# Second-layer attention: the tensor engine's score matmuls for the next and the current batch regrouped, with matching moves in the vector engine's order

A Trainium2 kernel in raw Bass, reviewed for correctness before it was run.

## The reference

~~~python
import numpy as np
import jax
import jax.numpy as jnp
def _softmax(x, axis=-1):
    return jax.nn.softmax(x, axis=axis)
def _gelu(x):
    return jax.nn.gelu(x, approximate=True)
def _silu(x):
    return jax.nn.silu(x)
def _sigmoid(x):
    return jax.nn.sigmoid(x)
def _layernorm(x, axis=-1, eps=1e-05):
    m = jnp.mean(x, axis=axis, keepdims=True)
    v = jnp.var(x, axis=axis, keepdims=True)
    return (x - m) / jnp.sqrt(v + eps)
def _scatter_add(tgt, idx, src, axis=0):
    return tgt.at[idx].add(src)
def _segment_sum(src, seg, n):
    return jax.ops.segment_sum(src, seg, n)
kernel_name = 'mk_seq_postln_d2_jaxref_r8_ccbb4c'
def setup_inputs(seed: int=0):
    np.random.seed(seed)
    _w = jnp.asarray
    def _L0_attn_setup():
        import jax, jax.numpy as jnp
        import numpy as np
        D_MODEL, D_K, D_V, N_HEADS = (128, 64, 64, 16)
        BATCH, N_CTX = (2, 256)
        def half_causal_allowed(n):
            i = jnp.arange(n)[:, None]
            j = jnp.arange(n)[None, :]
            top = (i < n // 2) & (j < n // 2)
            bot = (i >= n // 2) & (j <= i)
            return top | bot
        key = jax.random.key(seed)
        ks = jax.random.split(key, 8)
        s_in = 1.0 / np.sqrt(D_MODEL)
        s_out = 1.0 / np.sqrt(D_V * N_HEADS)
        return {'x': jax.random.normal(ks[0], (BATCH, N_CTX, D_MODEL), jnp.float32), 'Wq': jax.random.uniform(ks[1], (D_MODEL, D_K * N_HEADS), jnp.float32, -s_in, s_in), 'bq': jax.random.uniform(ks[2], (D_K * N_HEADS,), jnp.float32, -s_in, s_in), 'Wk': jax.random.uniform(ks[3], (D_MODEL, D_K * N_HEADS), jnp.float32, -s_in, s_in), 'bk': jax.random.uniform(ks[4], (D_K * N_HEADS,), jnp.float32, -s_in, s_in), 'Wv': jax.random.uniform(ks[5], (D_MODEL, D_V * N_HEADS), jnp.float32, -s_in, s_in), 'bv': jax.random.uniform(ks[6], (D_V * N_HEADS,), jnp.float32, -s_in, s_in), 'Wo': jax.random.uniform(ks[7], (D_V * N_HEADS, D_MODEL), jnp.float32, -s_out, s_out)}
    _L0_attn_in = _L0_attn_setup()
    def _L0_ffn_setup():
        import jax, jax.numpy as jnp
        import numpy as np
        TOP_K = 2
        NUM_EXPERTS = 8
        B, T, H, F = (4, 256, 128, 512)
        key = jax.random.key(seed)
        ks = jax.random.split(key, 6)
        s_in = 1.0 / np.sqrt(H)
        s_ff = 1.0 / np.sqrt(F)
        return {'x': jax.random.normal(ks[0], (B, T, H), dtype=jnp.float32), 'router_w': jax.random.normal(ks[1], (NUM_EXPERTS, H), dtype=jnp.float32) * s_in, 'router_b': jax.random.normal(ks[2], (NUM_EXPERTS,), dtype=jnp.float32) * 0.01, 'gate_w': jax.random.normal(ks[3], (NUM_EXPERTS, F, H), dtype=jnp.float32) * s_in, 'up_w': jax.random.normal(ks[4], (NUM_EXPERTS, F, H), dtype=jnp.float32) * s_in, 'down_w': jax.random.normal(ks[5], (NUM_EXPERTS, H, F), dtype=jnp.float32) * s_ff}
    _L0_ffn_in = _L0_ffn_setup()
    def _L1_attn_setup():
        import jax, jax.numpy as jnp
        import numpy as np
        B, T, D = (2, 256, 128)
        H = 16
        DH = D // H
        C = 128
        ROPE_BASE = 10000.0
        def _rope_cos_sin(t_len, d_head, dtype):
            inv_freq = 1.0 / ROPE_BASE ** (jnp.arange(0, d_head, 2, dtype=jnp.float32) / d_head)
            freqs = jnp.arange(t_len, dtype=jnp.float32)[:, None] * inv_freq[None, :]
            emb = jnp.concatenate([freqs, freqs], axis=-1)
            return (jnp.cos(emb).astype(dtype), jnp.sin(emb).astype(dtype))
        def _rotate_half(x):
            x1, x2 = jnp.split(x, 2, axis=-1)
            return jnp.concatenate([-x2, x1], axis=-1)
        def _apply_rope(x, cos, sin):
            return x * cos[None, None] + _rotate_half(x) * sin[None, None]
        key = jax.random.key(seed)
        ks = jax.random.split(key, 12)
        s = 0.02
        return {'x': jax.random.normal(ks[0], (B, T, D), dtype=jnp.float32), 'w_dk': jax.random.normal(ks[1], (D, C), dtype=jnp.float32) * s, 'b_dk': jnp.zeros((C,), dtype=jnp.float32), 'w_dv': jax.random.normal(ks[2], (D, C), dtype=jnp.float32) * s, 'b_dv': jnp.zeros((C,), dtype=jnp.float32), 'w_uk': jax.random.normal(ks[3], (C, D), dtype=jnp.float32) * s, 'b_uk': jnp.zeros((D,), dtype=jnp.float32), 'w_uv': jax.random.normal(ks[4], (C, D), dtype=jnp.float32) * s, 'b_uv': jnp.zeros((D,), dtype=jnp.float32), 'w_o': jax.random.normal(ks[5], (D, D), dtype=jnp.float32) * s, 'b_o': jnp.zeros((D,), dtype=jnp.float32)}
    _L1_attn_in = _L1_attn_setup()
    def _L1_ffn_setup():
        import jax, jax.numpy as jnp
        import numpy as np
        TOP_K = 2
        def gelu(x):
            return jax.nn.gelu(x, approximate=False)
        key = jax.random.key(seed)
        ks = jax.random.split(key, 6)
        B, L, D, H, E, S = (4, 256, 128, 256, 8, 2)
        sd = 0.02
        return {'x': jax.random.normal(ks[0], (B, L, D), dtype=jnp.float32), 'router_w': jax.random.normal(ks[1], (D, E), dtype=jnp.float32) * sd, 'router_b': jnp.zeros((E,), dtype=jnp.float32), 'w1': jax.random.normal(ks[2], (E, D, H), dtype=jnp.float32) * sd, 'b1': jnp.zeros((E, H), dtype=jnp.float32), 'w2': jax.random.normal(ks[3], (E, H, D), dtype=jnp.float32) * sd, 'b2': jnp.zeros((E, D), dtype=jnp.float32), 'sw1': jax.random.normal(ks[4], (S, D, H), dtype=jnp.float32) * sd, 'sb1': jnp.zeros((S, H), dtype=jnp.float32), 'sw2': jax.random.normal(ks[5], (S, H, D), dtype=jnp.float32) * sd, 'sb2': jnp.zeros((S, D), dtype=jnp.float32)}
    _L1_ffn_in = _L1_ffn_setup()
    _d = {'L0_attn_x': _L0_attn_in['x'], 'L0_attn_Wq': _L0_attn_in['Wq'], 'L0_attn_bq': _L0_attn_in['bq'], 'L0_attn_Wk': _L0_attn_in['Wk'], 'L0_attn_bk': _L0_attn_in['bk'], 'L0_attn_Wv': _L0_attn_in['Wv'], 'L0_attn_bv': _L0_attn_in['bv'], 'L0_attn_Wo': _L0_attn_in['Wo'], 'L0_ffn_router_w': _L0_ffn_in['router_w'], 'L0_ffn_router_b': _L0_ffn_in['router_b'], 'L0_ffn_gate_w': _L0_ffn_in['gate_w'], 'L0_ffn_up_w': _L0_ffn_in['up_w'], 'L0_ffn_down_w': _L0_ffn_in['down_w'], 'L1_attn_w_dk': _L1_attn_in['w_dk'], 'L1_attn_b_dk': _L1_attn_in['b_dk'], 'L1_attn_w_dv': _L1_attn_in['w_dv'], 'L1_attn_b_dv': _L1_attn_in['b_dv'], 'L1_attn_w_uk': _L1_attn_in['w_uk'], 'L1_attn_b_uk': _L1_attn_in['b_uk'], 'L1_attn_w_uv': _L1_attn_in['w_uv'], 'L1_attn_b_uv': _L1_attn_in['b_uv'], 'L1_attn_w_o': _L1_attn_in['w_o'], 'L1_attn_b_o': _L1_attn_in['b_o'], 'L1_ffn_router_w': _L1_ffn_in['router_w'], 'L1_ffn_router_b': _L1_ffn_in['router_b'], 'L1_ffn_w1': _L1_ffn_in['w1'], 'L1_ffn_b1': _L1_ffn_in['b1'], 'L1_ffn_w2': _L1_ffn_in['w2'], 'L1_ffn_b2': _L1_ffn_in['b2'], 'L1_ffn_sw1': _L1_ffn_in['sw1'], 'L1_ffn_sb1': _L1_ffn_in['sb1'], 'L1_ffn_sw2': _L1_ffn_in['sw2'], 'L1_ffn_sb2': _L1_ffn_in['sb2']}
    _x0 = _d['L0_attn_x']
    _d['L0_attn_x'] = jax.random.normal(jax.random.fold_in(jax.random.key(seed), 1), (16, 256, 128), dtype=_x0.dtype)
    del _x0
    return _d
def reference(L0_attn_x, L0_attn_Wq, L0_attn_bq, L0_attn_Wk, L0_attn_bk, L0_attn_Wv, L0_attn_bv, L0_attn_Wo, L0_ffn_router_w, L0_ffn_router_b, L0_ffn_gate_w, L0_ffn_up_w, L0_ffn_down_w, L1_attn_w_dk, L1_attn_b_dk, L1_attn_w_dv, L1_attn_b_dv, L1_attn_w_uk, L1_attn_b_uk, L1_attn_w_uv, L1_attn_b_uv, L1_attn_w_o, L1_attn_b_o, L1_ffn_router_w, L1_ffn_router_b, L1_ffn_w1, L1_ffn_b1, L1_ffn_w2, L1_ffn_b2, L1_ffn_sw1, L1_ffn_sb1, L1_ffn_sw2, L1_ffn_sb2):
    def _L0_attn_ref(x, Wq, bq, Wk, bk, Wv, bv, Wo):
        import jax, jax.numpy as jnp
        import numpy as np
        D_MODEL, D_K, D_V, N_HEADS = (128, 64, 64, 16)
        BATCH, N_CTX = (2, 256)
        def half_causal_allowed(n):
            i = jnp.arange(n)[:, None]
            j = jnp.arange(n)[None, :]
            top = (i < n // 2) & (j < n // 2)
            bot = (i >= n // 2) & (j <= i)
            return top | bot
        b, n, _ = x.shape
        h, dk, dv = (N_HEADS, D_K, D_V)
        q = (x @ Wq + bq).reshape(b, n, h, dk).transpose(0, 2, 1, 3)
        k = (x @ Wk + bk).reshape(b, n, h, dk).transpose(0, 2, 1, 3)
        v = (x @ Wv + bv).reshape(b, n, h, dv).transpose(0, 2, 1, 3)
        scores = jnp.einsum('bhqd,bhkd->bhqk', q / jnp.sqrt(jnp.float32(dk)), k)
        allowed = half_causal_allowed(n)
        scores = jnp.where(allowed, scores, -jnp.inf)
        attn = jax.nn.softmax(scores, axis=-1)
        out = jnp.einsum('bhqk,bhkd->bhqd', attn, v)
        out = out.transpose(0, 2, 1, 3).reshape(b, n, h * dv)
        return out @ Wo
    def _L0_ffn_ref(x, router_w, router_b, gate_w, up_w, down_w):
        import jax, jax.numpy as jnp
        import numpy as np
        TOP_K = 2
        NUM_EXPERTS = 8
        B, T, H, F = (4, 256, 128, 512)
        logits = jnp.einsum('bth,eh->bte', x, router_w) + router_b
        topv, topi = jax.lax.top_k(logits, TOP_K)
        gates = jax.nn.softmax(topv, axis=-1)
        def body(acc, inputs):
            e, gw, uw, dw = inputs
            w = jnp.sum(gates * (topi == e), axis=-1)
            h = jax.nn.silu(jnp.einsum('bth,fh->btf', x, gw)) * jnp.einsum('bth,fh->btf', x, uw)
            y = jnp.einsum('btf,hf->bth', h, dw)
            return (acc + y * w[..., None], None)
        init = jnp.zeros_like(x)
        xs = (jnp.arange(NUM_EXPERTS), gate_w, up_w, down_w)
        out, _ = jax.lax.scan(body, init, xs)
        return out
    def _L1_attn_ref(x, w_dk, b_dk, w_dv, b_dv, w_uk, b_uk, w_uv, b_uv, w_o, b_o):
        import jax, jax.numpy as jnp
        import numpy as np
        B, T, D = (2, 256, 128)
        H = 16
        DH = D // H
        C = 128
        ROPE_BASE = 10000.0
        def _rope_cos_sin(t_len, d_head, dtype):
            inv_freq = 1.0 / ROPE_BASE ** (jnp.arange(0, d_head, 2, dtype=jnp.float32) / d_head)
            freqs = jnp.arange(t_len, dtype=jnp.float32)[:, None] * inv_freq[None, :]
            emb = jnp.concatenate([freqs, freqs], axis=-1)
            return (jnp.cos(emb).astype(dtype), jnp.sin(emb).astype(dtype))
        def _rotate_half(x):
            x1, x2 = jnp.split(x, 2, axis=-1)
            return jnp.concatenate([-x2, x1], axis=-1)
        def _apply_rope(x, cos, sin):
            return x * cos[None, None] + _rotate_half(x) * sin[None, None]
        Bx, Tx, Dx = x.shape
        c_k = x @ w_dk + b_dk
        c_v = x @ w_dv + b_dv
        k = c_k @ w_uk + b_uk
        v = c_v @ w_uv + b_uv
        def split_heads(t):
            return t.reshape(Bx, Tx, H, DH).transpose(0, 2, 1, 3)
        q = split_heads(x)
        k = split_heads(k)
        v = split_heads(v)
        cos, sin = _rope_cos_sin(Tx, DH, x.dtype)
        q = _apply_rope(q, cos, sin)
        k = _apply_rope(k, cos, sin)
        scale = 1.0 / np.sqrt(DH)
        attn = jnp.einsum('bhid,bhjd->bhij', q, k) * scale
        attn = jax.nn.softmax(attn, axis=-1)
        out = jnp.einsum('bhij,bhjd->bhid', attn, v)
        out = out.transpose(0, 2, 1, 3).reshape(Bx, Tx, Dx)
        return out @ w_o + b_o
    def _L1_ffn_ref(x, router_w, router_b, w1, b1, w2, b2, sw1, sb1, sw2, sb2):
        import jax, jax.numpy as jnp
        import numpy as np
        TOP_K = 2
        def gelu(x):
            return jax.nn.gelu(x, approximate=False)
        B, L, D = x.shape
        E = router_b.shape[0]
        S = sw1.shape[0]
        xf = x.reshape(-1, D)
        sh = gelu(jnp.einsum('nd,sdh->snh', xf, sw1) + sb1[:, None, :])
        shared_out = (jnp.einsum('snh,shd->nd', sh, sw2) + sb2.sum(0)) / S
        gates = xf @ router_w + router_b
        topv, topi = jax.lax.top_k(gates, TOP_K)
        probs = jax.nn.softmax(topv, axis=-1)
        comb = jnp.einsum('nke,nk->ne', jax.nn.one_hot(topi, E, dtype=xf.dtype), probs)
        h = gelu(jnp.einsum('nd,edh->enh', xf, w1) + b1[:, None, :])
        y = jnp.einsum('enh,ehd->end', h, w2) + b2[:, None, :]
        moe_out = jnp.einsum('ne,end->nd', comb, y)
        return (shared_out + moe_out).reshape(B, L, D)
    x = L0_attn_x
    x = _layernorm(x + _L0_attn_ref(x, L0_attn_Wq, L0_attn_bq, L0_attn_Wk, L0_attn_bk, L0_attn_Wv, L0_attn_bv, L0_attn_Wo), axis=-1)
    x = _layernorm(x + _L0_ffn_ref(x, L0_ffn_router_w, L0_ffn_router_b, L0_ffn_gate_w, L0_ffn_up_w, L0_ffn_down_w), axis=-1)
    x = _layernorm(x + _L1_attn_ref(x, L1_attn_w_dk, L1_attn_b_dk, L1_attn_w_dv, L1_attn_b_dv, L1_attn_w_uk, L1_attn_b_uk, L1_attn_w_uv, L1_attn_b_uv, L1_attn_w_o, L1_attn_b_o), axis=-1)
    x = _layernorm(x + _L1_ffn_ref(x, L1_ffn_router_w, L1_ffn_router_b, L1_ffn_w1, L1_ffn_b1, L1_ffn_w2, L1_ffn_b2, L1_ffn_sw1, L1_ffn_sb1, L1_ffn_sw2, L1_ffn_sb2), axis=-1)
    return x
_drawn_inputs = setup_inputs
def setup_inputs(seed=0):
    import zlib
    import numpy as np
    out = dict(_drawn_inputs(seed))
    spreads = {'L1_attn_b_dk': (0.0, 0.8),
     'L1_attn_b_dv': (0.0, 0.8),
     'L1_attn_b_uk': (0.0, 0.8),
     'L1_attn_b_uv': (0.0, 0.33),
     'L1_attn_b_o': (0.0, 0.1),
     'L1_ffn_router_b': (0.0, 0.1),
     'L1_ffn_b1': (0.0, 0.649),
     'L1_ffn_b2': (0.0, 0.1),
     'L1_ffn_sb1': (0.0, 0.681),
     'L1_ffn_sb2': (0.0, 0.1)}
    factors = {'L0_attn_bq': 5.452,
     'L0_attn_bk': 8.0,
     'L1_attn_w_dk': 8.0,
     'L1_attn_w_dv': 8.0,
     'L1_attn_w_uk': 8.0,
     'L1_attn_w_uv': 7.502}
    for name, (base, spread) in spreads.items():
        noise = np.random.default_rng([zlib.crc32(name.encode()), seed]).standard_normal(out[name].shape)
        drawn = base * np.exp(spread * noise) if base else spread * noise
        out[name] = jnp.asarray(drawn.astype(out[name].dtype))
    for name, factor in factors.items():
        out[name] = (out[name] * factor).astype(out[name].dtype)
    return out
~~~

## The kernel before

This version passed the check below.

Parts that the change does not touch are left out, as marked.

~~~python
from contextlib import ExitStack
import concourse.bass as bass
from concourse import mybir
F32 = mybir.dt.float32
F32R = mybir.dt.float32r
BF16 = mybir.dt.bfloat16
I32 = mybir.dt.int32
U32 = mybir.dt.uint32
ALU = mybir.AluOpType
ACT = mybir.ActivationFunctionType
AX = mybir.AxisListType
P = 128
B, T = 16, 256
NT = B * T
QB = T // P
GT = 512
NG = NT // GT
GB = GT // P
EPS = 1e-5
PAD = T
XC = PAD + NT
H0, DK0 = 16, 64
HP = H0 // 2
# ... lines 24 to 31 left out
LOW = 32
BAND = 24
SELW = 4 * 4 * P
MASKED = -(2.0 ** 120)
XW = P + 4
STRIDE = NT + GT
IDLE = E0 * STRIDE
BR = 2 * P
NB = 2 * NT // BR + E0 - 1
XROWS = IDLE + E0 * BR
YROWS = 2 * NT + 2 * E0 * BR + 1
TAB = NB + 1
EARLY_BLOCKS = 8
LEVELS = 3
REST = TAB - EARLY_BLOCKS - E0
NB1 = 2 * NT // BR + E0 - 1
NTL = NT // P
LATE = 3
RC = dict(iota=(0, E0), eoff=(8, E0), base=(16, E0), rb0=(24, E0), tri=(32, E0 * E0), jj=(96, TAB),
          tok=(96 + TAB, NTL), thr1=(96 + TAB + NTL, NT // BR))
RCW = 96 + TAB + NTL + NT // BR
HG = 4
NGR = H1 // HG
class Counter:
    def __init__(self, eng, sem):
        self.eng, self.sem, self.base, self.per, self.k, self.i = eng, sem, 0, 0, 0, None
    def loop(self, i, per, first=0):
        assert self.i is None
        self.base, self.k, self.i, self.per = self.base + self.k - first * per, 0, i, per
# ... lines 61 to 80 left out
def front_buffers(nc, ctx, until_rows):
    f = Shared()
    f.sems = []
    sb = lambda name, shape, dt=F32: ctx.enter_context(nc.sbuf_tensor("f_" + name, shape, dt, side="right"))
    def sem(name):
        f.sems.append(nc.alloc_semaphore("f_" + name))
        return f.sems[-1]
    f.xth, f.xtl = sb("xth", [P, XC], F32R), sb("xtl", [P, XC], F32R)
    with ExitStack() as first:
        below = lambda name, shape: first.enter_context(nc.sbuf_tensor("f_" + name, shape, F32R, side="right"))
        f.stk = [below("stk0", [P, H1 // 4, 2, T])]
    f.w1 = sb("w1", [P, E1 * W1R])
    sb = lambda name, shape, dt=F32: until_rows.enter_context(nc.sbuf_tensor("f_" + name, shape, dt, side="right"))
# ... lines 94 to 132 left out
def front_tensor(nc, pe, g):
    f = g.front
    MISC = g.psum[:, 7, :]
# ... lines 136 to 152 left out
    def stack(k, bank):
# ... lines 154 to 157 left out
        return nc.tensor.matmul(out, f.marker[:, k, :], f.one_row, start=False, stop=True)
    def first_scores(h, q, p, bank):
        rows = slice(LOW * (h % HG), LOW * (h % HG + 1))
        return nc.tensor.matmul(bank[:, q * T:(q + 1) * T], f.stk[p][rows, h // HG, 0, q * P:(q + 1) * P],
# ... lines 162 to 168 left out
def front_scalar(nc, act, g):
    f = g.front
    MISC = g.psum[:, 7, :]
# ... lines 172 to 213 left out
def front_vector(nc, dve, g, chain):
    f = g.front
    MISC = g.psum[:, 7, :]
    def rotate_first(turned, sine, signal):
        chain.done(nc.vector.tensor_tensor(sine[:], turned, f.sin[:], ALU.mult))
        dve.sem_inc(signal, 1)
# ... lines 220 to 276 left out
def attention0_routed0(nc, ctx, g, d):
    sb = lambda name, shape, dt=F32: ctx.enter_context(nc.sbuf_tensor("a0_" + name, shape, dt))
    g.sems = []
    def sem(name):
        g.sems.append(nc.alloc_semaphore("a0_" + name))
        return g.sems[-1]
    SCALE = DK0 ** -0.5
    SW = 3 * P
    PERIODS = HP // 2
    SLOTS = EARLY_BLOCKS
    FB = FB0
    HB = FB // 2
# ... lines 289 to 297 left out
    sb = lambda name, shape, dt=F32: early.enter_context(nc.sbuf_tensor("a0_" + name, shape, dt, side="right"))
# ... lines 299 to 359 left out
    S = g.psum[:, 0:4, :]
    PT = g.psum[:, 4:6, :]
    TC = S[:, 0:2, SW:SW + P]
    QK = g.psum[:, 6, :]
    VO = g.psum[:, 7, :]
    LAST = g.psum[:, 6, QB * P:2 * QB * P].rearrange("p (q n) -> p q n", q=QB)
    LOGITS = QK[:, 0:QB * E0].rearrange("p (q e) -> p q e", q=QB)
    G, U = g.psum[:, 0:2, :], g.psum[:, 2:4, :]
    Y = g.psum[:, 4, 0:BR]
    FIRST_SCORE = 29
    SCORE_BANKS = (g.psum[:, 5, :], g.psum[:, 6, :])
# ... lines 371 to 400 left out
    CONSTS = 5
    EARLY = 2 * P
    parts = (slice(0, EARLY), slice(EARLY, HP * P))
    halves = lambda a: a[:].rearrange("p (q n) -> p q n", q=QB)
    SCATTERS = 2 * QB * 16
# ... lines 406 to 414 left out
    with nc.Block(no_gpsimd_drain=True) as block:
# ... lines 416 to 491 left out
        def _(act):
# ... lines 493 to 500 left out
            def exps(p, hp, h):
                act.wait_ge(nmx_done, p + 1)
                for q in range(QB):
                    at = slice(0, P) if q == 0 else slice(P, SW)
                    last = nc.scalar.activation(prob[:, hp % 4, h, at], S[:, 2 * (hp % 2) + h, at], ACT.Exp,
                                                bias=nmx[:, hp % 4, q, h:h + 1],
                                                accum_out=lsum[:, hp % 4, h, q:q + 1])
                last.then_inc(exp_done, 1)
            def turned(p, hp):
                act.wait_ge(pt_ps, p + 1)
                nc.scalar.activation(probt[:, hp % 2], PT[:, :, 0:SW], ACT.Copy).then_inc(pt_done, 1)
# ... lines 512 to 550 left out
            def stacks1(k, bank):
                act.wait_ge(f.stack_ps, k + 1)
                nc.scalar.activation(f.stk[0][:, k].rearrange("p a t -> p (a t)"), bank, ACT.Copy).then_inc(f.stack_act, 1)
            def front_step(j):
                if j == 16:
# ... lines 556 to 794 left out
        def _(dve):
            chain = Counter(dve, dve_chain)
            LOOPED = HP + 9
# ... lines 798 to 827 left out
            def first_sums(p, hp):
                dve.wait_ge(exp_done, p * 2 + 1)
                nc.vector.reciprocal(rl[:, hp % 4, 0, :], lsum[:, hp % 4, 0, :]).then_inc(rl_done, 1)
            def normalise(p, hp):
                dve.wait_ge(exp_done, p * 2 + 2)
                chain.done(nc.vector.reciprocal(rl[:, hp % 4, 1, :], lsum[:, hp % 4, 1, :]))
                nc.vector.tensor_scalar(prob[:, hp % 4, 1, 0:P], prob[:, hp % 4, 1, 0:P], rl[:, hp % 4, 1, 0:1], None, ALU.mult)
# ... lines 835 to 994 left out
            def stacks1(k, bank):
                dve.wait_ge(f.stack_ps, k + 1)
                nc.vector.tensor_copy(f.stk[0][:, k].rearrange("p a t -> p (a t)"), bank).then_inc(f.stack_dve, 1)
            def maxima1(h, bank):
                dve.wait_ge(f.s1_ps, h + 1)
# ... lines 1000 to 1190 left out
        def _(pe):
# ... lines 1192 to 1201 left out
            def project_v(hp):
# ... lines 1203 to 1207 left out
                last.then_inc(v_ps, 1)
            def scores(hp):
                heads = [(S[:, 2 * (hp % 2) + h, :], qkt[h * DK0:(h + 1) * DK0, hp % 2, 0, :],
                          qkt[h * DK0:(h + 1) * DK0, hp % 2, 1, :]) for h in range(2)]
# ... lines 1212 to 1241 left out
            def output(n):
# ... lines 1243 to 1246 left out
                last.then_inc(y_ps, 1)
            def output_pairs(first, last):
                for hp in range(first, last):
                    for q in range(QB):
# ... lines 1251 to 1378 left out
            def period(i, u, batch):
# ... lines 1380 to 1408 left out
                if u == 0 and batch != B - 1:
                    pe.wait_ge(exp_done, s * 2 + 2)
                    pe.wait_ge(x_in, i * 16 + 32)
                    rows_to_columns(xin, xtr_ps)
                if u == 2 and batch > 0:
                    pe.wait_ge(exp_done, s * 2 + 2)
                    pe.wait_ge(nrm_done, i)
                    rows_to_columns(nrm, ntr_ps)
# ... lines 1417 to 1425 left out
                if u == 3 and batch > 0:
                    pe.wait_ge(exp_done, s * 2 + 2)
                    router(i)
                if more:
                    pe.wait_ge(qk_done, s + 3)
                    project_qk(after_hp + 1)
                if u == 1 and batch > 0:
                    pe.wait_ge(exp_done, s * 2 + 2)
                    pe.wait_ge(ot_done, s - 2)
                    output(i)
# ... lines 1436 to 1453 left out
            turn(B * HP - 2, HP - 2)
            pe.wait_ge(exp_done, B * HP * 2)
            pe.wait_ge(lg_done, B - 1)
            ranks(B - 1, S[:, 1, :])
# ... lines 1458 to 1493 left out
def routed1(nc, ctx, g, d):
    sb = lambda name, shape, dt=F32: ctx.enter_context(nc.sbuf_tensor("m1_" + name, shape, dt))
    sem = lambda name: ctx.enter_context(nc.semaphore("m1_" + name))
    XSLOTS, WSLOTS, YSLOTS = 8, 4, 8
    N = NB1
# ... lines 1499 to 1506 left out
    H, Y, XT = g.psum[:, 0:2, :], g.psum[:, 4, 0:BR], g.psum[:, 6, 0:BR]
    W = S1 * FB1
    FIRST, KS = NG - LATE, LATE * W
    shid, syt = sb("shid", [P, W, GT]), sb("syt", [P, 2, GT])
    shid_h, shid_l = (g.hid_hl[:, a] for a in range(2))
    UP, YE, ER = g.psum[:, 2:4, :], g.psum[:, 5, :], g.psum[:, 7, :]
# ... lines 1513 to 1532 left out
    with nc.Block(no_gpsimd_drain=True) as block:
# ... lines 1534 to 1628 left out
        def _(act):
            def units(j):
# ... lines 1631 to 1636 left out
                last.then_inc(act_done, 1)
            def turned(j):
                act.wait_ge(xt_ps, j + 1)
                after(act, up_ps, j - 1)
# ... lines 1641 to 1715 left out
def attention1(nc, ctx, g, d):
    sb = lambda name, shape, dt=F32: ctx.enter_context(nc.sbuf_tensor("a1_" + name, shape, dt))
    g.sems = []
    def sem(name):
        g.sems.append(nc.alloc_semaphore("a1_" + name))
        return g.sems[-1]
    SCALE = DH1 ** -0.5
    NPR = H1 // 2
    VW = 32
    BT = QB * P
    prob = sb("prob", [P, 2, HG, QB * T])
    warm = sb("warm", [P, HG])
    ident_r = sb("ident_r", [P, P], F32R)
    buv = sb("buv", [P, P])
    f = g.front
    small32, wu, bias, vlat, k32 = f.small32, f.wu, f.bias, f.vlat, f.k32
    rq, rk, qk_h, qk_l, yin, stk = f.rq, f.rk, f.qk_h, f.qk_l, f.yin, f.stk
    stk.append(sb("stk1", [P, NGR, 2, T], F32R))
    v = sb("v", [P, 2, QB, H1, VW])
    osb = sb("osb", [P, NGR, T])
# ... lines 1736 to 1753 left out
    W, AHEAD = S1 * FB1, 3
    KS = (NG - LATE) * W
# ... lines 1756 to 1760 left out
    TB = NB1 + 1
# ... lines 1762 to 1766 left out
    ST = g.psum[:, 0:4, :]
    MT = ST[:, 1, 0:T]
    R0, R1, PV, MISC = (g.psum[:, k, :] for k in (4, 5, 6, 7))
    R = g.psum[:, 4:6, :]
    OS = (ST[:, 2, :], ST[:, 3, :])
# ... lines 1772 to 1775 left out
    q_high, k_high = sem("q_high"), sem("k_high")
    both_ps, both_act, pair_ps, pair_done, mt_done = sem("both_ps"), sem("both_act"), sem("pair_ps"), sem("pair_done"), f.mt_done
    st_ps, exp_done, pv_ps, osb_done = (sem(n) for n in ("st_ps", "exp_done", "pv_ps", "osb_done"))
    o_ps, o_done, ot_ps, ot_done, y_ps, rt_done, rows_ps, var_done, rstd_done, nrm_done, ntr_ps, nt_act, nt_done = (
        sem(n) for n in ("o_ps", "o_done", "ot_ps", "ot_done", "y_ps", "rt_done", "rows_ps", "var_done", "rstd_done",
                         "nrm_done", "ntr_ps", "nt_act", "nt_done"))
    stage_in, ws_high = sem("stage_in"), sem("ws_high")
# ... lines 1783 to 1792 left out
    UP = [ST[:, 0, :], ST[:, 1, :], ST[:, 2, :]]
    YE = [ST[:, 3, :], PV]
    LOADS = 6
    SCATTERS = 2 * QB * 16
    rc = lambda name: g.rc[:, RC[name][0]:sum(RC[name])]
    def within(n):
        return not isinstance(n, int) or n < B
    def follows(n):
        return not isinstance(n, int) or n > 0
    with nc.Block(no_gpsimd_drain=True) as block:
        @block.sync
        def _(sp):
            def rows_of(m, p):
                rows = g.yt[bass.ds(m * (2 * T), 2 * T)] if not isinstance(m, int) else g.yt[m * 2 * T:(m + 1) * 2 * T]
                sp.dma_start(yin[:, p], rows.rearrange("(q p k) f -> p q k f", p=P, k=2)).then_inc(y_in[p], 16)
            def clear(c):
                for e in range(E1):
                    at = c * GT + e * STRIDE
                    rows = g.xs[bass.ds(at, GT)] if not isinstance(c, int) else g.xs[at:at + GT]
                    sp.dma_start(rows.rearrange("(p r) f -> p (r f)", p=P), d["fill"][e]).then_inc(filled, 16)
            def loads(j):
# ... lines 1814 to 1824 left out
            sp.dma_start(stage[:], d["ws1"]).then_inc(stage_in, 16)
            with sp.Fori(0, B // 2 - 2) as j:
                loads(j)
            for j in (B // 2 - 2, B // 2 - 1):
                loads(j)
            sp.wait_ge(st_ps, (B - 1) * NPR)
            for half in range(2):
                part = slice(half * E1 // 2 * W1R, (half + 1) * E1 // 2 * W1R)
                sp.dma_start(g.w1[:, part], d["wr1"][:, part]).then_inc(w_in, 16)
            sp.wait_ge(w_in, 32)
        @block.tensor
        def _(pe):
            latents, keys, turn, incoming, stack, first_scores, maxima = front_tensor(nc, pe, g)
            def values(p):
                for q in range(QB):
                    last = nc.tensor.matmul(MISC[:, q * P:(q + 1) * P], vlat[:, p, q * P:(q + 1) * P], wu[:, 1, :],
                                            start=True, stop=True)
                last.then_inc(v_ps, 1)
            def two_stacks(k, banks):
                stack(k, banks[:, 0, :])
                stack(k + 1, banks[:, 1, :]).then_inc(both_ps, 1)
            def pair(i, p):
                for q in range(QB):
                    for c in range(2):
                        last = first_scores(2 * i + c, q, p, R[:, c, :])
                last.then_inc(pair_ps, 1)
            def scores(t, p):
                for k in range(QB):
                    for h in (2 * t, 2 * t + 1):
                        rows = slice(LOW * (h % HG), LOW * (h % HG + 1))
                        last = nc.tensor.matmul(ST[:, 2 * (t % 2) + h % 2, k * T:(k + 1) * T], stk[p][rows, h // HG, 1, k * P:(k + 1) * P],
                                                stk[p][rows, h // HG, 0, :], start=True, stop=True)
                last.then_inc(st_ps, 1)
            def outputs(k, p, n):
                pe.wait_ge(exp_done, n * NPR + 2 * k + 2)
                pe.wait_ge(osb_done, n * NGR + k + 1)
                for b in range(QB):
                    for j in range(HG):
                        rows = slice(32 * j, 32 * j + 32)
                        last = nc.tensor.matmul(PV[rows, (k % 2) * T:(k % 2 + 1) * T], v[:, p, b, HG * k + j, :],
                                                prob[:, k % 2, j, b * T:(b + 1) * T], start=b == 0, stop=b == QB - 1,
                                                tile_position=(0, 32 * j))
                last.then_inc(pv_ps, 1)
            def tail_heads(n, banks):
                pe.wait_ge(osb_done, n * NGR - (NGR - 1))
                for q in range(QB):
                    for k in range(NGR):
                        last = nc.tensor.transpose(banks[q][:, k * P:(k + 1) * P], osb[:, k, q * P:(q + 1) * P], g.ident[:])
                last.then_inc(o_ps, 1)
            def tail_columns(n, bank):
                pe.wait_ge(o_done, n)
                for q in range(QB):
                    last = nc.tensor.transpose(bank[:, q * P:(q + 1) * P], o[:, q, :], g.ident[:])
                last.then_inc(ot_ps, 1)
            def tail_project(at, n):
# ... lines 1880 to 1883 left out
                nc.tensor.matmul(out, ident_r[:], g.front.xtl[:, at], start=False, stop=True).then_inc(y_ps, 1)
            def tail_rows(n):
                for q in range(QB):
                    last = nc.tensor.transpose(MISC[:, q * P:(q + 1) * P], rt[:, q * P:(q + 1) * P], g.ident[:])
# ... lines 1888 to 1900 left out
                pe.wait_ge(cum_done, n)
                out = bank[:, 0:QB * 2 * E1]
                nc.tensor.matmul(out, before[:], oh[:].rearrange("p g e -> p (g e)"), start=True, stop=False)
                nc.tensor.matmul(out, g.ones[:], g.cum[:, 0:QB * 2, :].rearrange("p g e -> p (g e)"), start=False, stop=True
                                 ).then_inc(rank_ps, 1)
            for signal in (o_ps, ot_ps, y_ps, rows_ps, ntr_ps):
                pe.sem_inc(signal, 1)
            pe.wait_ge(f.ksin_done, 2)
            pe.wait_ge(q_split, 2)
            pe.wait_ge(k_split, 2)
            two_stacks(0, ST[:, 0:2, :])
            values(0)
            pe.wait_ge(rx_done, 3)
            latents(columns_of(2), 3, PV)
            keys(columns_of(2), 3, PV)
            pe.wait_ge(init, 1)
            def batches(i, routed):
                for p in range(2):
                    n = i * 2 + p
                    second, turned, fresh = within(n + 1), within(n + 2), within(n + 3)
                    tail = follows(n)
                    def first(i):
                        if second:
                            if i == 0:
                                pe.wait_ge(both_act, n * 2 + 2)
                            elif i == NPR // 2 and turned:
                                pe.wait_ge(both_act, n * 2 + 3)
                            else:
                                pe.wait_ge(pair_done, n * NPR + i)
                            pair(i, 1 - p)
                    if second:
                        if tail:
                            pe.wait_ge(pair_done, n * NPR)
                        two_stacks(NGR // 2, R)
                    if tail:
                        pe.wait_ge(exp_done, n * NPR - 1)
                        maxima(n + 1, MT)
                    if turned:
                        pe.wait_ge(k_done, n + 3)
                        pe.wait_ge(xsin_done, n + 3)
                    elif second:
                        pe.wait_ge(nt_done, n)
                    if second:
                        if not tail:
                            pe.wait_ge(v_done, 1)
                        values(1 - p)
                    if turned:
                        turn()
                    pe.wait_ge(mt_done, n + 1)
                    if not tail:
                        pe.wait_ge(both_act, 1)
                    scores(0, p)
                    if tail:
                        tail_heads(n + 1, OS)
                    if routed:
                        pe.wait_ge(nt_done, n)
                        pe.wait_ge(osb_done, n * NGR + 1)
                    first(0)
                    if routed:
                        router(columns_of(n - 2), PV)
                    if tail:
                        pe.wait_ge(o_done, n + 1)
                    scores(1, p)
                    first(1)
                    if second:
                        pe.wait_ge(v_done, n + 2)
                    if turned:
                        pe.wait_ge(ksin_done, n + 3)
                    if tail:
                        tail_columns(n + 1, MISC)
                    pe.wait_ge(exp_done, n * NPR + 1)
                    scores(2, p)
                    first(2)
                    if tail:
                        tail_project(columns_of(n - 1), n + 1)
                    pe.wait_ge(exp_done, n * NPR + 2)
                    scores(3, p)
                    first(3)
                    if tail:
                        pe.wait_ge(rt_done, n + 1)
                        tail_rows(n + 1)
                    if routed:
                        pe.wait_ge(lg_done, n - 1)
                    pe.wait_ge(v_done, n + 1)
                    outputs(0, p, n)
                    pe.wait_ge(exp_done, n * NPR + 3)
                    scores(4, p)
                    if routed:
                        pe.wait_ge(osb_done, n * NGR + 2)
                    if turned:
                        pe.wait_ge(q_split, n + 3)
                        pe.wait_ge(k_split, n + 3)
                        pe.wait_ge(pair_done, n * NPR + NPR // 2)
                        two_stacks(0, R)
                    if routed:
                        router_rows(n - 1, PV)
                    if tail:
                        tail_store(1 - p, n + 1)
                    pe.wait_ge(exp_done, n * NPR + 4)
                    scores(5, p)
                    first(4)
                    if routed:
                        pe.wait_ge(lt_done, n - 1)
                    outputs(1, p, n)
                    pe.wait_ge(exp_done, n * NPR + 5)
                    scores(6, p)
                    first(5)
                    if fresh:
                        if tail:
                            pe.wait_ge(nt_done, n + 1)
                        incoming(n + 4)
                    outputs(2, p, n)
                    scores(7, p)
                    first(6)
                    if fresh:
                        pe.wait_ge(rx_done, n + 4)
                        latents(columns_of(n + 3), n + 4)
                    first(7)
                    if routed:
                        pe.wait_ge(osb_done, n * NGR + 4)
                        ranks(n - 1, PV)
                    if fresh:
                        keys(columns_of(n + 3), n + 4)
                    if routed:
                        pe.wait_ge(rk_done, n - 1)
                    outputs(NGR - 1, p, n)
            batches(0, False)
            with pe.Fori(1, B // 2 - 2) as i:
                batches(i, True)
            batches(B // 2 - 2, True)
            batches(B // 2 - 1, True)
            def up(k):
                n, w = k // W, k % W
                e, f = w // FB1, w % FB1
                c, at = slice(e * W1C + f * P, e * W1C + (f + 1) * P), slice(PAD + n * GT, PAD + (n + 1) * GT)
                if k >= AHEAD:
                    pe.wait_ge(act_done, k - AHEAD + 1)
                split_mm(nc, UP[k % AHEAD], g.ws[:, 0, c], g.ws[:, 1, c], g.front.xth[:, at], g.front.xtl[:, at], True, True).then_inc(up_ps, 1)
            def down(k):
                n, w = k // W, k % W
                e, f = w // FB1, w % FB1
                c = slice(e * W1C + F1 + f * P, e * W1C + F1 + (f + 1) * P)
                pe.wait_ge(hid_done, k + 1)
                if w == 0 and n >= 2:
# ... lines 2045 to 2047 left out
            def expert_rows(n):
# ... lines 2049 to 2053 left out
                last.then_inc(er_ps, 1)
            pe.wait_ge(exp_done, B * NPR - 1)
            up(0)
            up(1)
            pe.wait_ge(exp_done, B * NPR)
            up(2)
            tail_heads(B + 1, (R0, R1))
            tail_columns(B + 1, R0)
            for k in range(KS):
# ... lines 2063 to 2071 left out
                if k == 2:
                    pe.wait_ge(rt_done, B + 1)
                    tail_rows(B + 1)
                if k == 3:
                    pe.wait_ge(lg_done, B - 1)
# ... lines 2077 to 2096 left out
        def _(act):
            latents, keys, incoming = front_scalar(nc, act, g)
            def exps(t, n):
                act.wait_ge(st_ps, n * NPR + t + 1)
                k = t // 2
                nc.scalar.activation(prob[:, k % 2, 2 * (t % 2):2 * (t % 2) + 2, :], ST[:, 2 * (t % 2):2 * (t % 2) + 2, :],
                                     ACT.Exp, scale=SCALE).then_inc(exp_done, 1)
            def outputs(k, n):
                act.wait_ge(pv_ps, n * NGR + k + 1)
                nc.scalar.activation(osb[:, k, :], PV[:, (k % 2) * T:(k % 2 + 1) * T], ACT.Copy).then_inc(osb_done, 1)
            def tail_columns(n, bank):
                act.wait_ge(ot_ps, n)
                nc.scalar.activation(ot[:], bank[:, 0:T], ACT.Copy).then_inc(ot_done, 1)
            def tail_residual(n):
                act.wait_ge(y_ps, n)
                nc.scalar.activation(rt[:], MISC[:, 0:T], ACT.Identity, bias=bias[:, 3:4]).then_inc(rt_done, 1)
            def tail_store(at, n):
                act.wait_ge(ntr_ps, n)
                nc.scalar.activation(g.front.xth[:, at], MISC[:, 0:T], ACT.Copy).then_inc(nt_act, 1)
            def router(n, bank):
                act.wait_ge(lg_ps, n)
                nc.scalar.activation(lgt[:], bank[0:E1, 0:T], ACT.Identity, bias=rb[0:E1, :]).then_inc(lg_done, 1)
            for signal in (ot_done, rt_done, nt_act):
                act.sem_inc(signal, 1)
            nc.scalar.activation(warm[:], g.ident[:, 0:HG], ACT.Exp)
            def two_stacks(k, p, banks, count):
                act.wait_ge(both_ps, count)
                nc.scalar.activation(stk[p][:, k:k + 2].rearrange("p k a t -> p k (a t)"), banks, ACT.Copy).then_inc(both_act, 1)
            def high(j, total, ready, signal, n):
                act.wait_ge(ready, n)
                nc.scalar.activation(qk_h[:, j, :], total[:], ACT.Copy).then_inc(signal, 1)
            two_stacks(0, 1, ST[:, 0:2, :], 1)
            latents(0, 3, PV)
            keys(3, PV)
            def batches(i, routed):
                for p in range(2):
                    n = i * 2 + p
                    second, turned, fresh = within(n + 1), within(n + 2), within(n + 3)
                    tail = follows(n)
                    if second:
                        two_stacks(NGR // 2, 1 - p, R, n * 2 + 2)
                    exps(0, n)
                    if routed:
                        router(n - 1, PV)
                    exps(1, n)
                    if turned:
                        high(0, rq, q_total, q_high, n + 1)
                    if tail:
                        tail_columns(n + 1, MISC)
                    exps(2, n)
                    if turned:
                        high(1, rk, k_total, k_high, n + 1)
                    if tail:
                        tail_residual(n + 1)
                    exps(3, n)
                    outputs(0, n)
                    exps(4, n)
                    if turned:
                        two_stacks(0, p, R, n * 2 + 3)
                    if tail:
                        tail_store(columns_of(n - 1), n + 1)
                    exps(5, n)
# ... lines 2159 to 2208 left out
        def _(pool):
# ... lines 2210 to 2257 left out
            weigh_rows(3, 1, 32)
            def batches(i, routed):
                for half in range(2):
                    n = i * 2 + half
# ... lines 2262 to 2284 left out
            def shared_weights(half):
                if half == 0:
                    pool.wait_ge(stage_in, 16)
                    nc.gpsimd.tensor_tensor(g.ws[:, 0, :], stage[:], one[:].to_broadcast([P, S1 * W1C]), ALU.mult).then_inc(ws_high, 1)
                else:
                    pool.wait_ge(ws_high, 1)
                    nc.gpsimd.tensor_tensor(g.ws[:, 1, :], stage[:], g.ws[:, 0, :].bitcast(F32), ALU.subtract)
# ... lines 2292 to 2310 left out
        def _(dve):
# ... lines 2312 to 2314 left out
            def maxima(i, count):
                dve.wait_ge(pair_ps, count)
                nc.vector.reduce_max(f.nmx[:, :, 2 * i:2 * i + 2].rearrange("p q h -> p h q"), R.rearrange("p h (q k) -> p h q k", q=QB),
                                     AX.X, negate=True).then_inc(pair_done, 1)
            def values(p, n):
                dve.wait_ge(v_ps, n)
# ... lines 2321 to 2352 left out
            def route(p, n):
# ... lines 2354 to 2366 left out
                nc.vector.tensor_copy(nrm[:, p, :, P + 1], topi[:, :, 0])
            def ranked(n, bank):
                dve.wait_ge(rank_ps, n)
                chain.done(nc.vector.tensor_tensor(ohr[:], oh[:].bitcast(F32), bank[:, 0:QB * 2 * E1].rearrange("p (g e) -> p g e", e=E1),
# ... lines 2371 to 2384 left out
            values(0, 1)
            rotate_q_first(3, PV)
            nc.vector.tensor_copy(ident_r[:], g.ident[:])
            nc.vector.tensor_copy(before[:], before32[:])
# ... lines 2389 to 2392 left out
            LOOPED = 2 * (8 + 5)
            def batches(i, routed):
                for p in range(2):
                    n = i * 2 + p
                    second, turned, fresh = within(n + 1), within(n + 2), within(n + 3)
                    tail = follows(n)
                    def maximum(i):
                        if second:
                            maxima(i, n * NPR + i + 1)
                    if tail:
                        add_maxima(p, MT, n + 1)
                    if turned:
                        dve.wait_ge(f.turn_ps, n + 3)
                    if second:
                        values(1 - p, n + 2)
                    if turned:
                        rotate_k_first(n + 3)
                    if tail:
                        tail_heads(n + 1, OS)
                    maximum(0)
                    if turned:
                        dve.wait_ge(both_ps, n * 2 + 2)
                        rotate_q_rest(n + 3)
                    maximum(1)
                    if turned:
                        rotate_k(n + 3)
                    maximum(2)
                    if fresh:
                        incoming_variances(n + 4)
                    maximum(3)
                    if tail:
                        variances(n + 1)
                    if fresh:
                        incoming_rows(n + 4)
                    if tail:
                        normalise(1 - p, n + 1)
                    if routed:
                        route_rows(n - 1, PV)
                    maximum(4)
                    if tail:
                        tail_store(columns_of(n - 1), n + 1)
                    maximum(5)
                    if fresh:
                        incoming_low(columns_of(n + 3), n + 4)
                    if routed:
                        route(p, n - 1)
                    maximum(6)
                    if routed:
                        ranked(n - 1, PV)
                    maximum(7)
                    if second:
                        dve.wait_ge(pair_done, n * NPR + NPR)
                        split_maxima()
                    if fresh:
                        rotate_q_first(n + 4)
                    if routed:
                        slots()
            batches(0, False)
            dve.sem_inc(dve_chain, 2 * 5 + 3)
            chain.k += 2 * 5 + 3
            with dve.Fori(1, B // 2 - 2) as i:
                chain.loop(i, LOOPED, 1)
                batches(i, True)
            chain.end(B // 2 - 2)
            batches(B // 2 - 2, True)
            batches(B // 2 - 1, True)
            def expert_low(k):
                w = k % W
                dve.wait_ge(hi_done, k + 1)
                nc.vector.tensor_tensor(hid_l[:, w, :], hid[:, w, :], hid_h[:, w, :].bitcast(F32), ALU.subtract
                                        ).then_inc(hid_done, 1)
            def add_experts(n):
                dve.wait_ge(er_ps, n + 1)
                dve.wait_ge(kept, 2 * n + 2)
                at = slice(n * GT, (n + 1) * GT)
                nc.vector.tensor_tensor(g.x1[:, at], g.x1[:, at], R1, ALU.add).then_inc(added, 1)
            wide = lambda a: a.unsqueeze(1).to_broadcast([P, TB, E1])
# ... lines 2470 to 2499 left out
            for k in range(KS):
# ... lines 2501 to 2513 left out
                if k == 7:
                    ranked(B - 1, R0)
                    slots()
                if k == 9:
                    route_rows(B, R0)
                    route((B - 1) % 2, B)
                if k == 12:
                    ranked(B, R0)
                    slots(idx_last)
                if k == 14:
# ... lines 2524 to 2530 left out
def final1(nc, ctx, g, d):
    sb = lambda name, shape, dt=F32: ctx.enter_context(nc.sbuf_tensor("f1_" + name, shape, dt))
    sem = lambda name: ctx.enter_context(nc.semaphore("f1_" + name))
# ... lines 2534 to 2543 left out
    with nc.Block(no_gpsimd_drain=True) as block:
        @block.sync
        def _(sp):
            def load(n):
                for h in range(2 if n == 0 else 1):
                    part = slice(h * GB // 2, (h + 1) * GB // 2) if n == 0 else slice(0, GB)
                    at = slice((n * GB + part.start) * 2 * P, (n * GB + part.stop) * 2 * P)
                    sp.dma_start(yin[:, n, part], g.yt[at].rearrange("(b p k) f -> p b k f", p=P, k=2)
                                 ).then_inc(half_in if n == 0 and h == 0 else y_in[n], 16)
            def store(n):
                sp.wait_ge(out_done, n + 1)
# ... lines 2555 to 2569 left out
        def _(pe):
            def experts(n):
                for b in range(GB):
                    if n == 0 and b == 0:
                        pe.wait_ge(half_in, 16)
                    if b == (GB // 2 if n == 0 else 0):
                        pe.wait_ge(y_in[n], 16)
                    for c in range(2):
# ... lines 2578 to 2611 left out
INS = dict(x="L0_attn_x", wq="L0_attn_Wq", wk="L0_attn_Wk", wv="L0_attn_Wv", wo="L0_attn_Wo")
def layout(inputs):
# ... lines 2614 to 2643 left out
    angle = np.tile(inv.astype(np.float32), P // half)[:, None] * np.arange(T, dtype=np.float32)[None, :]
# ... lines 2645 to 2687 left out
def program(nc, d):
    with ExitStack() as ctx:
        g = Shared()
        keep = lambda name, shape, dt=F32: ctx.enter_context(nc.sbuf_tensor(name, shape, dt))
        g.psum = ctx.enter_context(nc.psum_tensor("psum", [P, 8, 512], F32))
# ... lines 2693 to 2699 left out
        xs = [nc.dram_tensor(f"xs{k}", (XROWS, XW), F32).ap() for k in range(2)]
        yt = [nc.dram_tensor(f"yt{k}", (YROWS, P), F32).ap() for k in range(2)]
        g.xs, g.next_xs, g.yt = xs[0], xs[1], yt[0]
        with ExitStack() as c:
            g.w = c.enter_context(nc.sbuf_tensor("w0", [P, E0 * W0C], F32))
            g.wd = c.enter_context(nc.sbuf_tensor("wd0", [P, E0 * F0], F32))
# ... lines 2706 to 2728 left out
def kernel(**inputs):
# ... lines 2730 to 2734 left out
    d = {k: nc.dram_tensor("in_" + k, a.shape, mybir.dt.from_np(a.dtype), kind="ExternalInput").ap()
         for k, a in arrays.items()}
    d["out"] = nc.dram_tensor("out", (GT + NT, P), F32, kind="ExternalOutput").ap()
# ... lines 2738 to 2741 left out
~~~

## The change

Each K=32 score matmul uses only one 32-row strip of the PE array. The change issues half of pair `i` for the next batch's maxima, then half of scores `t = i + 1` for the current batch, and repeats, so that four consecutive matmuls use four different row strips and four different PSUM banks. The waits that guard both parts are taken together in `pair_and_scores`. `tail_rows`, `route_rows` and `ranked` move a little later, so that the score pipeline is served first.

~~~diff
--- before.py
+++ after.py
@@ -1842,20 +1842,18 @@
                 last.then_inc(v_ps, 1)
             def two_stacks(k, banks):
                 stack(k, banks[:, 0, :])
                 stack(k + 1, banks[:, 1, :]).then_inc(both_ps, 1)
-            def pair(i, p):
-                for q in range(QB):
-                    for c in range(2):
-                        last = first_scores(2 * i + c, q, p, R[:, c, :])
-                last.then_inc(pair_ps, 1)
-            def scores(t, p):
-                for k in range(QB):
-                    for h in (2 * t, 2 * t + 1):
-                        rows = slice(LOW * (h % HG), LOW * (h % HG + 1))
-                        last = nc.tensor.matmul(ST[:, 2 * (t % 2) + h % 2, k * T:(k + 1) * T], stk[p][rows, h // HG, 1, k * P:(k + 1) * P],
-                                                stk[p][rows, h // HG, 0, :], start=True, stop=True)
-                last.then_inc(st_ps, 1)
+            def part_of_pair(i, q, p):
+                for c in range(2):
+                    last = first_scores(2 * i + c, q, p, R[:, c, :])
+                return last
+            def part_of_scores(t, k, p):
+                for h in (2 * t, 2 * t + 1):
+                    rows = slice(LOW * (h % HG), LOW * (h % HG + 1))
+                    last = nc.tensor.matmul(ST[:, 2 * (t % 2) + h % 2, k * T:(k + 1) * T], stk[p][rows, h // HG, 1, k * P:(k + 1) * P],
+                                            stk[p][rows, h // HG, 0, :], start=True, stop=True)
+                return last
             def outputs(k, p, n):
                 pe.wait_ge(exp_done, n * NPR + 2 * k + 2)
                 pe.wait_ge(osb_done, n * NGR + k + 1)
                 for b in range(QB):
@@ -1918,17 +1916,34 @@
                 for p in range(2):
                     n = i * 2 + p
                     second, turned, fresh = within(n + 1), within(n + 2), within(n + 3)
                     tail = follows(n)
-                    def first(i):
+                    def may_pair(i):
+                        if i == 0:
+                            pe.wait_ge(both_act, n * 2 + 2)
+                        elif i == NPR // 2 and turned:
+                            pe.wait_ge(both_act, n * 2 + 3)
+                        else:
+                            pe.wait_ge(pair_done, n * NPR + i)
+                    def pair(i):
                         if second:
-                            if i == 0:
-                                pe.wait_ge(both_act, n * 2 + 2)
-                            elif i == NPR // 2 and turned:
-                                pe.wait_ge(both_act, n * 2 + 3)
-                            else:
-                                pe.wait_ge(pair_done, n * NPR + i)
-                            pair(i, 1 - p)
+                            may_pair(i)
+                            part_of_pair(i, 0, 1 - p)
+                            part_of_pair(i, 1, 1 - p).then_inc(pair_ps, 1)
+                    def scores(t):
+                        part_of_scores(t, 0, p)
+                        part_of_scores(t, 1, p).then_inc(st_ps, 1)
+                    def pair_and_scores(i, t):
+                        if second:
+                            may_pair(i)
+                        pe.wait_ge(exp_done, n * NPR + t - 1)
+                        if not second:
+                            scores(t)
+                            return
+                        part_of_pair(i, 0, 1 - p)
+                        part_of_scores(t, 0, p)
+                        part_of_pair(i, 1, 1 - p).then_inc(pair_ps, 1)
+                        part_of_scores(t, 1, p).then_inc(st_ps, 1)
                     if second:
                         if tail:
                             pe.wait_ge(pair_done, n * NPR)
                         two_stacks(NGR // 2, R)
@@ -1948,44 +1963,38 @@
                         turn()
                     pe.wait_ge(mt_done, n + 1)
                     if not tail:
                         pe.wait_ge(both_act, 1)
-                    scores(0, p)
+                    scores(0)
                     if tail:
                         tail_heads(n + 1, OS)
                     if routed:
                         pe.wait_ge(nt_done, n)
                         pe.wait_ge(osb_done, n * NGR + 1)
-                    first(0)
+                    pair(0)
                     if routed:
                         router(columns_of(n - 2), PV)
                     if tail:
                         pe.wait_ge(o_done, n + 1)
-                    scores(1, p)
-                    first(1)
+                    scores(1)
                     if second:
                         pe.wait_ge(v_done, n + 2)
                     if turned:
                         pe.wait_ge(ksin_done, n + 3)
                     if tail:
                         tail_columns(n + 1, MISC)
-                    pe.wait_ge(exp_done, n * NPR + 1)
-                    scores(2, p)
-                    first(2)
+                    pair_and_scores(1, 2)
                     if tail:
                         tail_project(columns_of(n - 1), n + 1)
-                    pe.wait_ge(exp_done, n * NPR + 2)
-                    scores(3, p)
-                    first(3)
-                    if tail:
-                        pe.wait_ge(rt_done, n + 1)
-                        tail_rows(n + 1)
+                    pair_and_scores(2, 3)
                     if routed:
                         pe.wait_ge(lg_done, n - 1)
                     pe.wait_ge(v_done, n + 1)
                     outputs(0, p, n)
-                    pe.wait_ge(exp_done, n * NPR + 3)
-                    scores(4, p)
+                    pair_and_scores(3, 4)
+                    if tail:
+                        pe.wait_ge(rt_done, n + 1)
+                        tail_rows(n + 1)
                     if routed:
                         pe.wait_ge(osb_done, n * NGR + 2)
                     if turned:
                         pe.wait_ge(q_split, n + 3)
@@ -1995,28 +2004,23 @@
                     if routed:
                         router_rows(n - 1, PV)
                     if tail:
                         tail_store(1 - p, n + 1)
-                    pe.wait_ge(exp_done, n * NPR + 4)
-                    scores(5, p)
-                    first(4)
+                    pair_and_scores(4, 5)
                     if routed:
                         pe.wait_ge(lt_done, n - 1)
                     outputs(1, p, n)
-                    pe.wait_ge(exp_done, n * NPR + 5)
-                    scores(6, p)
-                    first(5)
+                    pair_and_scores(5, 6)
                     if fresh:
                         if tail:
                             pe.wait_ge(nt_done, n + 1)
                         incoming(n + 4)
                     outputs(2, p, n)
-                    scores(7, p)
-                    first(6)
+                    pair_and_scores(6, 7)
                     if fresh:
                         pe.wait_ge(rx_done, n + 4)
                         latents(columns_of(n + 3), n + 4)
-                    first(7)
+                    pair(7)
                     if routed:
                         pe.wait_ge(osb_done, n * NGR + 4)
                         ranks(n - 1, PV)
                     if fresh:
@@ -2425,25 +2429,25 @@
                     if fresh:
                         incoming_rows(n + 4)
                     if tail:
                         normalise(1 - p, n + 1)
+                    maximum(4)
                     if routed:
                         route_rows(n - 1, PV)
-                    maximum(4)
                     if tail:
                         tail_store(columns_of(n - 1), n + 1)
                     maximum(5)
                     if fresh:
                         incoming_low(columns_of(n + 3), n + 4)
                     if routed:
                         route(p, n - 1)
                     maximum(6)
-                    if routed:
-                        ranked(n - 1, PV)
                     maximum(7)
                     if second:
                         dve.wait_ge(pair_done, n * NPR + NPR)
                         split_maxima()
+                    if routed:
+                        ranked(n - 1, PV)
                     if fresh:
                         rotate_q_first(n + 4)
                     if routed:
                         slots()
~~~

## The check

The check is the build for the chip, then a run in the instruction-level simulator with its race detector on. The run must end, and the outputs must be finite and agree with the reference within bounds. The ways it can end:

A. it passes
B. a data race: two accesses to the same memory (SBUF, PSUM or DRAM) that nothing orders, a PSUM bank conflict among them
C. a semaphore race: a wait that different increments can meet, or an increment or clear that is not ordered with a wait and can change what the wait sees
D. deadlock or hang: instructions wait on each other for ever, whether the build finds the cycle, the simulator stops, or the run times out
E. NaN or inf turns up in an output or on the way
F. wrong values: finite, but they differ from the reference by more than the check allows
G. a read of memory that was never written or still holds another tile's data, or an access out of bounds
H. the build refuses the kernel: no space, an operand or instruction that the hardware rules do not allow, or a check of the builder such as low-precision accumulation
I. the chip stops the program with an error

## The review, before the run

**ST banks (0–3).** Scores `t` write banks `2*(t%2)` and the next one, and `exps(t)` reads them.
- The helper waits `exp_done >= n*NPR + t - 1`, which covers exps 0 to t-2, the last reader of that bank pair.
- For t=2..6 this equals the removed waits 1..5. For t=7 it is 6, which `outputs(2)` already supplied.
- `scores(0)` keeps `mt_done`, and `scores(1)` keeps `o_done`.
- `st_ps` sits on the last k=1 matmul, once per t, so there are still 8 per batch.

**R banks (4, 5).** `may_pair` keeps the three old cases, and it runs before the first half of the pair.
- `pair_ps` sits on the second half, so `maxima` sees a full pair.
- Within each R bank the order is still q=0, then q=1. The scores matmuls in between go to other banks, so the written-bits are undisturbed.
- Pair `i` and scores `i+1` use opposite row strips, {0,32} against {64,96}.
- `two_stacks(0, R)` still follows pair 3 and waits `pair_done n*NPR + 4`. Pair 4 waits `both_act n*2 + 3`.

**stk.** ACT's `two_stacks(0, p, ...)` overwrites groups 0–1 of `stk[p]` after `exps(4)`, hence after scores 0–4 have finished. Pairs read `stk[1-p]`. The `w1` load waits `st_ps >= (B-1)*NPR`; scores 7 of n=14 is still the last reader of `stk[0]`, and it carries that increment.

**MISC (7).** The chain remains `tail_columns`, `tail_project`, `tail_rows`, `tail_store`, `incoming`, with its waits. `tail_rows` moves past `outputs(0)` and scores 4, neither of which touches MISC.

**PV (6).** The `lg_done`, `osb_done`, `lt_done` and `rk_done` gates are unchanged. Between `ranks` and `rk_done` the only other PE work shown is `keys`, which is not given PV.

**Deadlock, one batch traced.**
- Scores 2 now wait for maximum 0. Vector needs the earlier `maxima`, `values`, `turn` and `tail_heads` outputs to reach it.
- Pair 3 precedes `tail_rows`, and vector does maximum 3 before `variances`. These agree.
- `normalise` precedes maximum 4, and PE `tail_store` precedes pair 4. These agree.
- `route_rows` now follows maximum 4. PE issues pair 4 before it waits `lt_done`, so there is no cycle.
- Pair 5 comes after `lt_done`, and vector does `route_rows` before maximum 5.
- Scores 7 wait for maximum 5, which comes before `incoming_low`, so `rx_done` is not involved.
- `ranked` now follows maximum 7. PE issues pair 7 before `ranks`, and waits `rk_done` after it.
- ACT's visible order (exps 3, outputs 0, exps 4, `two_stacks`, `tail_store`) finds every producer already issued.

**Edge trips.** At n=0 there is no tail, and `may_pair(0)` waits `both_act` 2. At n=14 there is no `turned`, so pair 4 waits `pair_done`. At n=15 there is no `second`, so the helper waits `exp_done`, issues scores and returns. The routing steps on vector then keep their old order.

**Vector same-engine order: the place that deserves the least trust.** `ranked` used to be followed by `dve.wait_ge(pair_done, n * NPR + NPR)` before `slots()`. That wait could have hidden a missing wait between the two, and it now precedes `ranked`. However, the tail calls `ranked(B - 1, R0)` and `slots()` back to back, and n=15 already did so too, so the pair orders itself. `route_rows` followed by `route` is likewise adjacent in the tail. The number of `chain` increments per trip does not change, so `LOOPED` and the padding of 13 still match.

**Build.** The new closures are called in their own iteration. No visible code still uses the removed outer `pair` and `scores`. The symbolic wait values have the same form as existing ones. Each dot product is unchanged, so the numerics are too.

What remains is the elided ACT and Pool code, where an unseen wait could depend on the old order.

A 91%, B 3%, C 1%, D 3%, E 0.3%, F 0.7%, G 0.3%, H 0.5%, I 0.2%.

Forecast: A

## The result

The version passed the check. It also gave the right result on a Trainium2 chip.

## Why

In the check and in the chip run the regrouping held. No run with a part left out is shown, so each slip below is not run.

**Scores banks.** `scores(t)` writes banks `2 * (t % 2)` and the next, which `exps(t - 2)` last read. The helper waits `exp_done >= n * NPR + t - 1`, and exps 0 to t-2 make exactly t-1 increments. For t = 2 to 6 these are the removed waits 1 to 5. For t = 7 the value is 6, which `outputs(2, p, n)` had already awaited. Where no other wait covers the step, a count one lower would let the matmuls write a bank that ScalarE may still be reading.

**R banks.** All of `may_pair(i)` stands before the first half of the pair, so neither half overwrites R while the last `maxima` or ScalarE's `two_stacks` reads it. `pair_ps` rides only on `part_of_pair(i, 1, 1 - p)`. On the first half, it would have let `reduce_max` read R before the q = 1 columns were written.

**Matmuls of two kinds in turn.** Within a helper, pair `i` and scores `i + 1` take opposite row strips, {0, 32} and {64, 96}. Pair halves go to banks 4 and 5, scores to an ST bank pair. Every bank therefore sees one strip inside a helper. The scores use `start=True, stop=True` on separate column ranges. The Trainium skill's page on PSUM says a first matmul clears status bits, not data, so the second column range leaves the first intact.

**Order between engines.** Scores 2 to 4 already stood behind pairs 1 to 3, and so behind maxima 0 to 2, in the old order. New, among other things, is that scores 5 stand behind the wait of pair 4, that scores 6 and 7 stand behind the waits for maxima 4 and 5, and that pairs 1 to 3 stand behind the `exp_done` waits of scores 2 to 4.
- On the tensor engine, `pair(0)` stands before `pair_and_scores(1, 2)`, so VectorE can reach `maximum(0)` first.
- `pair_and_scores(3, 4)` stands before `tail_rows`, and VectorE has `maximum(3)` before `variances`.
- `tail_store` stands before `pair_and_scores(4, 5)`, and VectorE has `normalise` before `maximum(4)`.
- The tensor engine's `lt_done` wait stands after pair 4, and `route_rows` stands after `maximum(4)`.
- `pair(7)` stands before `ranks`, and `ranked` stands after `maximum(7)`. The wait for `rk_done` comes after both.

None of these waits points forward to work queued behind itself.

**Last batches.** Pairs are issued for n = 0 to 14, so `pair_done` ends at 15 * 8 = 120. At n = 15, `may_pair(1)` would ask for 121 and never return. The line `if second:` in the helper keeps it out, and the early return still issues both halves of the scores. At n = 14 `turned` is false, so pair 4 waits `pair_done` 116 instead of `both_act` 31, which ScalarE would not supply: its count stops at 30.

**Stack buffers.** ScalarE refills groups 0 and 1 of `stk[p]` after `exps(4, n)`. Scores 0 to 3 use those groups, and `st_ps` is raised on the second half of each scores step. Pairs read `stk[1 - p]`.

**VectorE order.** The work inside a trip is reordered, not added or dropped, so `LOOPED = 2 * (8 + 5)` still fits. `ranked` followed by `slots` was already adjacent at n = 15.

The bodies of `slots`, `ranked` and the Pool block are not printed in full, so their internal ordering rests on the pass. How much time the change saves is not shown.

## On a chip

The Trainium skill's page on PSUM says that TensorE writes from different row tiles into one bank and quadrant can collide, with wrong sums or an error; whether the simulator models this is not shown. The code gives each bank one row strip within a helper, and the version also gave the right result on a Trainium2 chip. How many chip runs were made is not shown.

## The review in hindsight

The forecast was right. The deciding step was the engine-by-engine trace, together with the arithmetic "covers exps 0 to t-2, the last reader of that bank pair" and the check that `pair_ps` sits on the second half. The edge-trip lines for n = 14 and n = 15 closed the two places described above where a wait could never be met. The line "Scores 2 now wait for maximum 0" names an order that was not new: the old code issued `first(1)`, with that wait, before `scores(2, p)`.

One step was thin. The review says pair and scores use opposite row strips and that the scores go to other banks, but it does not state the rule about different row tiles writing one bank, which is the hazard that interleaving such matmuls could raise. The helper's strips and banks satisfy it. The suspicion about `ranked` and `slots` was closed from visible code, by their existing adjacency.

## What to carry to other kernels

When two instruction groups are interleaved, check that every wait of a group stands before that group's first half, and that each completion increment rides on its last half. Recount the waits on the final trips, where one group no longer exists and its semaphore has stopped rising. For row-tiled matmuls, list row strip against PSUM bank for the new neighbours. When waits are merged, place each new wait and its producer in the order of their engines to look for a cycle.
